# A change to a kernel

A Trainium2 kernel in raw Bass. Each change is traced through the code before it is run; then its result is given, and at the end why.

## The inputs

From the reference program:

~~~python
kernel_name = 'mk_adaln_attn_ffn_d1_seqx_r8_47e517'
~~~

The reference program's inputs, by name, type and shape:

~~~text
x: float32 [4, 256, 256]
fside_BxSxS_0: float32 [4, 256, 256]
cond_512: float32 [4, 64]
L0_cond_w: float32 [256]
L0_cond_u: float32 [256]
L0_attn_W_K: float32 [16, 128, 256]
L0_attn_W_Q: float32 [16, 128, 256]
L0_attn_W_V: float32 [16, 128, 256]
L0_attn_W_O: float32 [256, 2048]
L0_cond2_w: float32 [256]
L0_cond2_u: float32 [256]
L0_ffn_gate_w: float32 [8, 256]
L0_ffn_expert_w: float32 [8, 256, 256]
L0_ffn_expert_b: float32 [8, 256]
~~~

## The kernel

This version passes the check below. Parts that the changes do not touch are left out, as marked.

~~~python
import concourse.bass as bass
import concourse.mybir as mybir
from concourse.alu_op_type import AluOpType as ALU
ACT = mybir.ActivationFunctionType
AX = mybir.AxisListType
F32, F32R, F16 = mybir.dt.float32, mybir.dt.float32r, mybir.dt.float16
BF16, U32 = mybir.dt.bfloat16, mybir.dt.uint32
P = 128
B, T, C = 4, 256, 256
TD = 64
H, DH = 16, 128
E = 8
CB = C // P
N = B * T
PAIR = 2 * T
NPAIR = B // 2
GROUPS, GH = 4, 4
HEADS = NPAIR * GH
TB = PAIR // P
SLOT = CB * GH * DH
SLOT_Q, SLOT_K, SLOT_V, SLOT_O = range(4)
EXPERT_SLOTS = (SLOT_V, SLOT_Q, SLOT_K, SLOT_O)
SCALE = float(DH) ** -0.5
MASKED = -1e10
LIFT = 2.0 ** 15
PROJ_AHEAD = TB + 2
PROJ_GROUP = HEADS * 2 + NPAIR * TB
UNITS_GROUP = HEADS * 2
ZO_GROUP = HEADS + NPAIR * CB
COND1_DVE, COND1_ACT, COND1_POOL = (17, 15), 4, (5, 7)
GATE_STEPS = 3 + 4 * TB
COND2_DVE, COND2_ACT, COND2_POOL = 15, 3, 7
def head_plan(group):
    proj, zo = 0, (1 + CB if group == "first" else 0)
    steps = []
    for p in range(NPAIR):
        for h in range(GH):
            last_pair = group == "last" and p == NPAIR - 1
            step = {"p": p, "h": h, "hd": p * GH + h}
            step["next_qk"] = not (last_pair and h == GH - 1)
            if step["next_qk"]:
                step["q"] = proj
                proj += 1
                step["k"] = proj
                proj += 1
            step["v"] = []
            chunks = ([[], [], [0, 1], [2, 3]] if group == "first" else [[0], [], [1], [2, 3]]) if p == 0 else [[], [], [0, 1], [2, 3]]
            if not last_pair:
                for t in chunks[h]:
                    step["v"].append((t, proj))
                    proj += 1
            step["o"] = []
            if h == 1 and not (group == "first" and p == 0):
                for c in range(CB):
                    step["o"].append((c, zo))
                    zo += 1
            step["prev"] = not (group == "first" and p == 0 and h == 0)
            step["prev_h"], step["prev_p"] = (h - 1) % GH, p if h else 1 - p
            step["prev_units"] = [2 * step["hd"] - 2, 2 * step["hd"] - 1] if step["prev"] else []
            step["z"] = zo
            zo += step["prev"]
            steps.append(step)
    return steps
FIRST, MIDDLE, LAST = head_plan("first"), head_plan("middle"), head_plan("last")
PROJ_TOTAL = PROJ_AHEAD + PROJ_GROUP * (GROUPS - 1) + max(s["k"] for s in LAST if s["next_qk"]) + 1
def zo_base(g):
    return ZO_GROUP * g - 1 - CB
ZO_UNITS = zo_base(GROUPS)
ZO_TOTAL = ZO_UNITS + 1
ZO_X0 = zo_base(GROUPS - 1) + LAST[GH + 1]["o"][-1][1] + 1
def proj_base(g):
    return PROJ_GROUP * g + PROJ_AHEAD
def proj_bank(i):
    return i % 3
def zo_bank(i):
    return (i + zo_base(0)) % 2
def last_event(plan, p, kind):
    return max(e for s in plan if s["p"] == p for _, e in s[kind])
def build(nc, ctx, ap):
    def sb(name, shape, dt):
        return ctx.enter_context(nc.sbuf_tensor(name, shape, dt))
    def sem(name):
        return ctx.enter_context(nc.semaphore(name))
# ... lines 84 to 88 left out
    expert_b = sb("expert_b", [E, C], F32)
    identf = sb("identf", [P, P], F32)
    ident16 = sb("ident16", [P, P], F16)
    identb = sb("identb", [P, P], BF16)
# ... lines 93 to 96 left out
    tdec = sb("tdec", [P, B], F32)
    tout = sb("tout", [P, B], F32)
    ew = sb("ew", [P, 2, CB], F32)
    decay = sb("decay", [P, 2, CB, B], F32)
    tiles = sb("tiles", [P, 2, 7, CB, T], F32)
    ratio2 = sb("ratio2", [P, CB, N], F32)
    y2 = sb("y2", [P, CB, N], F32)
    y_hi = sb("y_hi", [P, CB, N], F32R)
    y_lo = sb("y_lo", [P, CB, N], F32R)
# ... lines 106 to 121 left out
    z_lo = sb("z_lo", [P, GH, PAIR], F32R)
    logit = sb("logit", [P, TB, E], F32)
    best = sb("best", [P, TB, E], F32)
    besti = sb("besti", [P, TB, E], U32)
    bestf = sb("bestf", [P, TB, E], F32)
    gap = sb("gap", [P, TB], F32)
    gw2 = sb("gw2", [P, TB], F32)
    gw1 = sb("gw1", [P, TB], F32)
    gsec = sb("gsec", [P, TB, E], F32)
    gates = sb("gates", [P, NPAIR, TB, E], F32)
    gatesT = tiles[0:E, 0, 2:2 + NPAIR].rearrange("e p c n -> e p (c n)")
    acc = fT[:, :, :].rearrange("p c (k o) -> p (c k) o", o=C)
    def ps(name, dt=F32):
        return ctx.enter_context(nc.psum_tensor(name, [P, 512 if dt == F32 else 1024], dt))
    psA = [ps("psA0"), ps("psA1"), ps("psA2")]
    psS = [ps("psS0"), ps("psS1")]
    psT = ps("psT", F16)
    psZ = [ps("psZ0"), ps("psZ1")]
    psE = [psA[0], psA[1], psZ[0], psZ[1]]
    psG = psA[2]
    psB = psS
    in_small, in_f0, in_x0, in_f1, in_x1, in_late = (sem(f"in_{n}") for n in ("small", "f0", "x0", "f1", "x1", "late"))
    raw_v, raw_qk, raw_o = sem("raw_v"), sem("raw_qk"), sem("raw_o")
    consts = sem("consts")
    const_step = sem("const_step")
    pre_dve, pre_act = sem("pre_dve"), sem("pre_act")
    c1_dve, c1_act, c1_pool = ([sem(f"c1_{n}{k}") for k in range(2)] for n in ("dve", "act", "pool"))
    c2_dve, c2_act, c2_pool = sem("c2_dve"), sem("c2_act"), sem("c2_pool")
    yhi_done, ylo_done = sem("yhi_done"), sem("ylo_done")
    whi_v, whi_qk, whi_o = sem("whi_v"), sem("whi_qk"), sem("whi_o")
    wlo_v, wlo_qk, wlo_o = sem("wlo_v"), sem("wlo_qk"), sem("wlo_o")
    projected, proj_hi, proj_lo = sem("projected"), sem("proj_hi"), sem("proj_lo")
    scored, topped, ntopped, exped = sem("scored"), sem("topped"), sem("ntopped"), sem("exped")
    summed, recipd, halved_hi, halved = sem("summed"), sem("recipd"), sem("halved_hi"), sem("halved")
    transposed, pT_ready = sem("transposed"), sem("pT_ready")
    zo_done, z_hi_done, zo_read = sem("zo_done"), sem("z_hi_done"), sem("zo_read")
    sigmoid2, y2_done, y2hi_done, y2lo_done = (sem(n) for n in ("sigmoid2", "y2_done", "y2hi_done", "y2lo_done"))
    logits_done, gate_step, gate_soft, gates_done = (sem(n) for n in ("logits_done", "gate_step", "gate_soft", "gates_done"))
    gT_done, gT_copied, based, base_copied = (sem(n) for n in ("gT_done", "gT_copied", "based", "base_copied"))
    expert_done, expert_half, expert_read, stored = (sem(n) for n in ("expert_done", "expert_half", "expert_read", "stored"))
    block = ctx.enter_context(nc.Block())
    @block.sync
    def _(sp):
        sp.dma_start(wu[:], ap["wu"]).then_inc(in_small, 16)
        sp.dma_start(temb[:], ap["temb"].partition_broadcast(P)).then_inc(in_small, 16)
        sp.dma_start(fT[:, :, 0:PAIR], ap["fT"][:, :, 0:PAIR]).then_inc(in_f0, 16)
        sp.dma_start(xT[:, :, 0:PAIR], ap["xT"][:, :, 0:PAIR]).then_inc(in_x0, 16)
        def load(g):
            if g:
                sp.wait_ge(wlo_v, g)
            sp.dma_start(raw[:, SLOT_V], ap["weights"][g, :, SLOT_V]).then_inc(raw_v, 16)
            if g:
                sp.wait_ge(wlo_qk, g * GH)
            sp.dma_start(raw[:, SLOT_Q:SLOT_K + 1], ap["weights"][g, :, SLOT_Q:SLOT_K + 1]).then_inc(raw_qk, 16)
            if g:
                sp.wait_ge(wlo_o, g)
            sp.dma_start(raw[:, SLOT_O], ap["weights"][g, :, SLOT_O]).then_inc(raw_o, 16)
        load(0)
        sp.dma_start(fT[:, :, PAIR:N], ap["fT"][:, :, PAIR:N]).then_inc(in_f1, 16)
        sp.dma_start(xT[:, :, PAIR:N], ap["xT"][:, :, PAIR:N]).then_inc(in_x1, 16)
        sp.dma_start(gate_w[:], ap["gate_w"]).then_inc(in_late, 16)
        sp.dma_start(expert_b[:], ap["expert_b"]).then_inc(in_late, 16)
        for g in range(1, GROUPS + 1):
            load(g)
        for k in range(NPAIR * TB):
            sp.wait_ge(expert_read, (k // TB) * 4 * TB + 3 * TB + k % TB + 1)
            sp.dma_start(ap["out"][k * P:(k + 1) * P, :], acc[:, k, :]).then_inc(stored, 16)
        sp.wait_ge(stored, 16 * NPAIR * TB)
    EK, EUK, EKV, DF, DB, NF, NB = range(7)
    VCOPY = tiles[:, 1, 6]
    def keys(b):
        return fT[:, :, bass.ds(b * T, T)] if not isinstance(b, int) else fT[:, :, b * T:(b + 1) * T]
    def cols(t, b):
        return t[:, :, bass.ds(b * T, T)] if not isinstance(b, int) else t[:, :, b * T:(b + 1) * T]
    def col(t, b):
        return t[:, bass.ds(b, 1)] if not isinstance(b, int) else t[:, b:b + 1]
    def dec(w, c, b):
        d = decay[:, w, c]
        return (d[:, bass.ds(b, 1)] if not isinstance(b, int) else d[:, b:b + 1]).to_broadcast([P, T])
    def steps_of(b, w):
        if w == 0:
            k = b % 2
            n = b // 2
            return (lambda i: tiles[:, k, i]), (c1_dve[k], c1_act[k], c1_pool[k]), (n * COND1_DVE[0], n * COND1_ACT, n * COND1_POOL[0])
        return (lambda i: tiles[:, 0, i]), (c2_dve, c2_act, c2_pool), (b * COND2_DVE, b * COND2_ACT, b * COND2_POOL)
    def sum_on_pool(b, w):
        return w == 1 or b >= 2
    def cond_dve(dve, b, w):
        tile, (done, act, pool), (d0, a0, p0) = steps_of(b, w)
        f = keys(b)
        if w == 0 and b >= 2:
            dve.wait_ge(done, d0)
            dve.wait_ge(act, a0)
            dve.wait_ge(pool, p0)
            dve.wait_ge(yhi_done, b - 1)
            dve.wait_ge(ylo_done, b - 1)
        if w == 1:
            dve.wait_ge(c1_dve[0], sum(COND1_DVE))
            dve.wait_ge(c1_dve[1], sum(COND1_DVE))
            dve.wait_ge(yhi_done, B)
            dve.wait_ge(ylo_done, B)
            if not isinstance(b, int) or b > 0:
                dve.wait_ge(done, d0)
                dve.wait_ge(pool, p0)
        if w == 0:
            dve.wait_ge(in_f0 if b < 2 else in_f1, 16)
        dve.tensor_scalar(tile(EK), f, 30.0, None, ALU.min).then_inc(done, 1)
        for c in range(CB):
            dve.tensor_scalar(tile(EUK)[:, c], f[:, c], wu[:, 2 * w + 1, c:c + 1], 30.0, ALU.add, ALU.min).then_inc(done, 1)
        yield
        dve.wait_ge(act, a0 + 1)
        for c in range(CB):
            dve.tensor_tensor_scan(tile(DF)[:, c], dec(w, c, b), tile(EK)[:, c], 0.0, ALU.mult, ALU.add).then_inc(done, 1)
        for c in range(CB):
            dve.tensor_tensor_scan(tile(DB)[:, c][:, ::-1], dec(w, c, b), tile(EK)[:, c][:, ::-1], 0.0, ALU.mult, ALU.add).then_inc(done, 1)
        yield
        dve.wait_ge(pool, p0 + 1)
        for c in range(CB):
            dve.tensor_tensor_scan(tile(NF)[:, c], dec(w, c, b), tile(EKV)[:, c], 0.0, ALU.mult, ALU.add).then_inc(done, 1)
        for c in range(CB):
            dve.tensor_tensor_scan(tile(NB)[:, c][:, ::-1], dec(w, c, b), tile(EKV)[:, c][:, ::-1], 0.0, ALU.mult, ALU.add).then_inc(done, 1)
        yield
        n = d0 + 11
        if not sum_on_pool(b, w):
            dve.wait_ge(done, d0 + 7)
            dve.tensor_tensor(tile(DF), tile(DF), tile(DB), ALU.add).then_inc(done, 1)
            dve.wait_ge(pool, p0 + 2)
            dve.wait_ge(done, d0 + 12)
            dve.tensor_tensor(tile(DF), tile(DF), tile(EUK), ALU.add).then_inc(done, 1)
            yield
            n += 2
            dve.wait_ge(done, n)
        else:
            dve.wait_ge(pool, p0 + 4)
        if w == 0:
            dve.wait_ge(act, a0 + 4)
            dve.scalar_tensor_tensor(tile(DF), tile(DF), 1e-8, tile(EK), ALU.max, ALU.mult).then_inc(done, 1)
        else:
            dve.tensor_scalar(tile(DF), tile(DF), 1e-8, None, ALU.max).then_inc(done, 1)
        dve.wait_ge(done, n + 1)
        dve.reciprocal(tile(DB)[:, 0], tile(DF)[:, 0]).then_inc(done, 1)
        yield
        dve.reciprocal(tile(DB)[:, 1], tile(DF)[:, 1]).then_inc(done, 1)
        yield
        dve.wait_ge(pool, p0 + (7 if sum_on_pool(b, w) else 5))
        dve.wait_ge(done, n + 3)
        y = tile(NB) if w == 0 else cols(ratio2, b)
        dve.scalar_tensor_tensor(y, tile(NF), col(tout, b), tile(DB), ALU.mult, ALU.mult).then_inc(done, 1)
        yield
    def cond_act(act, b, w):
        tile, (dve, done, pool), (d0, a0, p0) = steps_of(b, w)
        act.wait_ge(dve, d0 + 1)
        act.activation(tile(EK), tile(EK), ACT.Exp).then_inc(done, 1)
        if w == 1:
            act.activation(VCOPY, keys(b), ACT.Copy).then_inc(done, 1)
        act.wait_ge(dve, d0 + 3)
        act.activation(tile(EUK), tile(EUK), ACT.Exp).then_inc(done, 1)
        yield
        if w == 0:
            act.wait_ge(in_x0 if b < 2 else in_x1, 16)
            act.wait_ge(dve, d0 + 7)
            act.wait_ge(pool, p0 + 2)
            act.activation(tile(EK), cols(xT, b), ACT.Exp, scale=-1.0).then_inc(done, 1)
            act.wait_ge(done, a0 + 3)
            act.activation(tile(EK), tile(EK), ACT.Copy, bias=1.0).then_inc(done, 1)
            yield
            act.wait_ge(dve, d0 + COND1_DVE[b // 2])
            act.activation(cols(y_hi, b), tile(NB), ACT.Copy).then_inc(yhi_done, 1)
            yield
    def cond_pool(pool, b, w):
        tile, (dve, act, done), (d0, a0, p0) = steps_of(b, w)
        f = keys(b) if w == 0 else VCOPY
        if w == 1:
            pool.wait_ge(act, a0 + 2)
        pool.wait_ge(act, a0 + 1)
        pool.tensor_tensor(tile(EKV), tile(EK), f, ALU.mult).then_inc(done, 1)
        pool.wait_ge(act, a0 + 2 + w)
        pool.tensor_tensor(tile(EUK), tile(EUK), tile(EK), ALU.subtract).then_inc(done, 1)
        yield
        n = p0 + 2
        if sum_on_pool(b, w):
            pool.wait_ge(dve, d0 + 7)
            pool.tensor_tensor(tile(DF), tile(DF), tile(DB), ALU.add).then_inc(done, 1)
            pool.wait_ge(done, n + 1)
            pool.tensor_tensor(tile(DF), tile(DF), tile(EUK), ALU.add).then_inc(done, 1)
            n += 2
            yield
        pool.wait_ge(dve, d0 + 11)
        pool.tensor_tensor(tile(NF), tile(NF), tile(NB), ALU.add).then_inc(done, 1)
        pool.wait_ge(done, p0 + 2)
        pool.tensor_tensor(tile(EKV), tile(EUK), f, ALU.mult).then_inc(done, 1)
        pool.wait_ge(done, n + 2)
        pool.tensor_tensor(tile(NF), tile(NF), tile(EKV), ALU.add).then_inc(done, 1)
        yield
        if w == 0:
            if b == 1:
                return
            pool.wait_ge(yhi_done, b + 1)
            pool.tensor_tensor(cols(y_lo, b), tile(NB), cols(y_hi, b).bitcast(F32), ALU.subtract).then_inc(ylo_done, 1)
            yield
    def weights_of(kind, h=None):
        if kind == "qk":
            return lambda t: t[:, SLOT_Q:SLOT_K + 1, :, h * DH:(h + 1) * DH]
        return lambda t: t[:, SLOT_V if kind == "v" else SLOT_O]
    @block.gpsimd
    def _(pool):
        pool.memset(identf[:], 0.0).then_inc(const_step, 1)
        pool.memset(ident16[:], 0.0).then_inc(const_step, 1)
        pool.memset(identb[:], 0.0).then_inc(const_step, 1)
        pool.memset(negmask[:], 0.0).then_inc(const_step, 1)
        pool.wait_ge(const_step, 4)
        for m in (identf, ident16, identb):
            pool.affine_select(out=m[:], in_=m[:], compare_op=ALU.not_equal, fill=1.0, base=0,
                               pattern=[[-1, P]], channel_multiplier=1).then_inc(consts, 1)
        pool.affine_select(out=negmask[:], in_=negmask[:], compare_op=ALU.is_ge, fill=MASKED, base=0,
                           pattern=[[-1, P]], channel_multiplier=1).then_inc(consts, 1)
        pool.memset(pT[:, :, :, 0:P].bitcast(F32), 0.0).then_inc(consts, 1)
        for e in range(E):
            pool.memset(iota[:, e:e + 1], float(e)).then_inc(consts, 1)
        def refill(kind, g, h=None):
            view = weights_of(kind, h)
            hi, lo = {"v": (whi_v, wlo_v), "qk": (whi_qk, wlo_qk), "o": (whi_o, wlo_o)}[kind]
            pool.wait_ge(hi, (g * GH + h if kind == "qk" else g) + 1)
            pool.tensor_tensor(view(w_lo), view(raw), view(w_hi).bitcast(F32), ALU.subtract).then_inc(lo, 1)
        c = [cond_pool(pool, b, 0) for b in range(B)]
        next(c[0])
        next(c[1])
        next(c[0])
        refill("v", 0)
        next(c[0])
        next(c[1])
        refill("qk", 0, 0)
        refill("qk", 0, 1)
        next(c[2])
        next(c[3])
        refill("qk", 0, 2)
        next(c[2])
        next(c[2])
        refill("qk", 0, 3)
        next(c[3])
        next(c[2])
        next(c[3])
        next(c[3])
        def group(g):
            if not isinstance(g, int):
                for _ in cond_pool(pool, g, 1):
                    pass
            refill("o", g)
            refill("v", g + 1)
            refill("qk", g + 1, 0)
            refill("qk", g + 1, 1)
            if isinstance(g, int) and g == 0:
                for _ in cond_pool(pool, 0, 1):
                    pass
            refill("qk", g + 1, 2)
            refill("qk", g + 1, 3)
# ... lines 378 to 382 left out
    def _(act):
# ... lines 384 to 389 left out
        def refill(kind, g, h=None, freed=None):
            view = weights_of(kind, h)
            landed, hi = {"v": (raw_v, whi_v), "qk": (raw_qk, whi_qk), "o": (raw_o, whi_o)}[kind]
            act.wait_ge(landed, g * 16 + 16)
            if freed is not None:
                act.wait_ge(*freed)
            act.activation(view(w_hi), view(raw), ACT.Copy).then_inc(hi, 1)
        def project_hi(out, i, bank):
            act.wait_ge(projected, i + 1)
            act.activation(out, psA[bank][:], ACT.Copy).then_inc(proj_hi, 1)
        c = [cond_act(act, b, 0) for b in range(B)]
        next(c[0])
# ... lines 402 to 419 left out
        def transposed_copy(g, k):
            act.wait_ge(transposed, g * UNITS_GROUP + k + 1)
            act.activation(pT[:, k % 2, :, P:4 * P], psT[:, 0:6 * P].rearrange("p (a n) -> p a n", a=2),
                           ACT.Copy).then_inc(pT_ready, 1)
        def z_high(h, i, bank):
            act.wait_ge(zo_done, i + 1)
            act.activation(z_hi[:, h], psZ[bank][:], ACT.Copy, scale=1.0 / LIFT).then_inc(z_hi_done, 1)
        def group(g, plan, extra):
            for s in plan:
                hd, par = s["hd"], (s["hd"] + 1) % 2
                if s["prev"]:
                    transposed_copy(g, s["prev_units"][0])
                act.wait_ge(ntopped, g * HEADS + hd + 1)
                for k in (0, 1):
                    act.activation(prob[:, k, 0:P], psS[k][:, 0:P], ACT.Exp, scale=SCALE,
                                   bias=ntop[:, k, 0:1], accum_out=ssum[:, k, 0:1])
                    act.activation(prob[:, k, P:3 * P], psS[k][:, 2 * P:4 * P], ACT.Exp, scale=SCALE,
                                   bias=ntop[:, k, 1:2], accum_out=ssum[:, k, 1:2]).then_inc(exped, 1)
                if s["next_qk"]:
                    project_hi(qk_hi[:, par, 0], proj_base(g) + s["q"], proj_bank(s["q"]))
                if s["next_qk"]:
                    project_hi(qk_hi[:, par, 1], proj_base(g) + s["k"], proj_bank(s["k"]))
                if s["prev"]:
                    transposed_copy(g, s["prev_units"][1])
                for f in extra.get((s["p"], s["h"], "a"), ()):
                    f()
                def z():
                    if s["prev"]:
                        z_high(s["prev_h"], zo_base(g) + s["z"], zo_bank(s["z"]))
                if s["h"] == 0:
                    z()
                for t, i in s["v"]:
                    project_hi(v_hi[:, 1 - s["p"], t], proj_base(g) + i, proj_bank(i))
                if s["h"]:
                    z()
                for f in extra.get((s["p"], s["h"], "c"), ()):
                    f()
        def extras(g, plan):
            first = isinstance(g, int) and g == 0
            c2 = cond_act(act, g, 1)
            out = {
                (1, 0, "a"): [lambda: refill("v", g + 1, freed=(projected, proj_base(g) + last_event(plan, 0, "v") + 1))],
                (1, 0, "c"): [lambda: refill("qk", g + 1, 0, (projected, proj_base(g) + plan[3]["k"] + 1))],
                (1, 1, "a"): [lambda: refill("qk", g + 1, 1, (projected, proj_base(g) + plan[4]["k"] + 1))],
                (1, 2, "a"): [lambda: refill("qk", g + 1, 2, (projected, proj_base(g) + plan[5]["k"] + 1))],
                (1, 3, "a"): [lambda: refill("qk", g + 1, 3, (projected, proj_base(g) + plan[6]["k"] + 1))],
            }
            if first:
                out[(0, 0, "a")] = [lambda: next(c[2])]
                out[(0, 0, "c")] = [lambda: next(c[3])]
                out[(0, 1, "a")] = [lambda: next(c[2])]
                out[(0, 2, "c")] = [lambda: next(c[3])]
                out[(1, 0, "a")].append(lambda: next(c2))
            else:
                out[(0, 0, "a")] = [lambda: next(c2)]
                out[(0, 2, "a")] = [lambda: refill("o", g, freed=(zo_done, zo_base(g) + MIDDLE[1]["o"][-1][1] + 1))]
            if plan is LAST:
                out[(1, 1, "c")] = [lambda: y2_sigmoid(0), lambda: y2_sigmoid(1)]
                out[(1, 2, "c")] = [lambda: y2_hi(0), lambda: y2_hi(1)]
            return out
        def y2_sigmoid(b):
            act.wait_ge(zo_read, ZO_X0 if b < 2 else ZO_TOTAL + CB)
            act.activation(cols(y2, b), cols(xT, b), ACT.Sigmoid).then_inc(sigmoid2, 1)
        def y2_hi(b):
            act.wait_ge(y2_done, b + 1)
            act.wait_ge(projected, proj_base(GROUPS - 1) + LAST[2]["k"] + 1 if b < 2 else PROJ_TOTAL)
            act.activation(cols(y_hi, b), cols(y2, b), ACT.Copy).then_inc(y2hi_done, 1)
        group(0, FIRST, extras(0, FIRST))
        with act.Fori(1, GROUPS - 1) as g:
            group(g, MIDDLE, extras(g, MIDDLE))
        group(GROUPS - 1, LAST, extras(GROUPS - 1, LAST))
        def gate_softmax(p):
            act.wait_ge(gate_step, p * GATE_STEPS + 2 + 2 * TB)
            act.activation(gw2[:], gap[:], ACT.Sigmoid).then_inc(gate_soft, 1)
            act.activation(gw1[:], gap[:], ACT.Sigmoid, scale=-1.0).then_inc(gate_soft, 1)
        def copies(p):
            act.wait_ge(gT_done, p + 1)
            act.activation(gatesT[:, p], psG[0:E, :], ACT.Copy).then_inc(gT_copied, 1)
            for k in range(2):
                act.wait_ge(based, 2 * p + k + 1)
                act.activation(acc[:, p * TB + 2 * k:p * TB + 2 * k + 2],
                               psB[k][:].rearrange("p (a n) -> p a n", a=2), ACT.Copy).then_inc(base_copied, 1)
# ... lines 502 to 514 left out
    def _(dve):
        dve.wait_ge(in_small, 32)
        dve.tensor_reduce(tsum[:], temb[:], AX.X, ALU.add).then_inc(pre_dve, 1)
        dve.wait_ge(pre_act, 3)
        dve.tensor_scalar(tf[:], tf[:], 1.0, None, ALU.add).then_inc(pre_dve, 1)
        dve.wait_ge(pre_dve, 2)
        dve.reciprocal(tf[:], tf[:]).then_inc(pre_dve, 1)
        dve.wait_ge(pre_dve, 3)
        dve.tensor_scalar(tdec[:], tf[:], 0.5, 0.5, ALU.mult, ALU.add).then_inc(pre_dve, 1)
        dve.tensor_scalar(tout[:], tf[:], 0.2, 0.8, ALU.mult, ALU.add).then_inc(pre_dve, 1)
        dve.wait_ge(pre_dve, 5)
        for w in range(2):
            for c in range(CB):
                dve.tensor_scalar(decay[:, w, c], tdec[:], ew[:, w, c:c + 1], None, ALU.mult).then_inc(pre_dve, 1)
        dve.wait_ge(pre_dve, 9)
        def project_lo(out, hi, i, bank):
            dve.wait_ge(proj_hi, i + 1)
            dve.tensor_tensor(out, psA[bank][:], hi.bitcast(F32), ALU.subtract).then_inc(proj_lo, 1)
        c = [cond_dve(dve, b, 0) for b in range(B)]
        for b in (0, 1, 0, 1, 0, 0, 0, 0, 0, 1, 1, 1, 1, 1):
            next(c[b])
        dve.wait_ge(ylo_done, 1)
        dve.wait_ge(yhi_done, 2)
        dve.tensor_tensor(cols(y_lo, 1), tiles[:, 1, NB], cols(y_hi, 1).bitcast(F32), ALU.subtract).then_inc(ylo_done, 1)
        for t, stage in zip(range(TB), (2, 3, 2, 2)):
            project_lo(v_lo[:, 0, t], v_hi[:, 0, t], t, proj_bank(t))
            next(c[stage])
        for j in range(2):
            project_lo(qk_lo[:, 0, j], qk_hi[:, 0, j], TB + j, proj_bank(TB + j))
        def maxima(g, hd):
            for k in (0, 1):
                dve.wait_ge(scored, g * UNITS_GROUP + 2 * hd + k + 1)
                dve.tensor_reduce(top[:, k, 0:1], psS[k][:, 0:P], AX.X, ALU.max).then_inc(topped, 1)
                dve.tensor_reduce(top[:, k, 1:2], psS[k][:, 2 * P:4 * P], AX.X, ALU.max).then_inc(topped, 1)
            dve.wait_ge(topped, 4 * (g * HEADS + hd + 1))
            dve.tensor_scalar(ntop[:], top[:], -SCALE, None, ALU.mult).then_inc(ntopped, 1)
        def sums(g, hd):
            dve.wait_ge(exped, 2 * (g * HEADS + hd + 1))
            dve.tensor_scalar(ssmall[:], ssum[:], 1.0 / LIFT, None, ALU.mult).then_inc(summed, 1)
        def reciprocals(g, hd):
            dve.wait_ge(summed, g * HEADS + hd + 1)
            dve.reciprocal(rsum[:], ssmall[:]).then_inc(recipd, 1)
        ROWS = ((slice(0, P), 0), (slice(P, 3 * P), 1))
        def high_part(g, hd, k):
            if k == 0:
                dve.wait_ge(recipd, g * HEADS + hd + 1)
            if not (isinstance(g, int) and g == 0 and hd == 0):
                dve.wait_ge(transposed, g * UNITS_GROUP + 2 * hd + k - 1)
            for c, q in ROWS:
                dve.tensor_scalar(prob16[:, k, 0, c], prob[:, k, c], rsum[:, k, q:q + 1], None, ALU.mult).then_inc(halved_hi, 1)
        def low_part(g, hd, k):
            dve.wait_ge(halved_hi, 2 * (g * UNITS_GROUP + 2 * hd + k) + 2)
            for c, q in ROWS:
                dve.scalar_tensor_tensor(prob16[:, k, 1, c], prob[:, k, c], rsum[:, k, q:q + 1], prob16[:, k, 0, c],
                                         ALU.mult, ALU.subtract).then_inc(halved, 1)
        def add_output(p, c, i, bank):
            dve.wait_ge(zo_done, i + 1)
            dve.wait_ge(zo_read, i)
            x = xT[:, c, p * PAIR:(p + 1) * PAIR]
            dve.tensor_tensor(x, psZ[bank][:], x, ALU.add).then_inc(zo_read, 1)
        def z_low(h, n, bank):
            dve.wait_ge(z_hi_done, n)
            dve.scalar_tensor_tensor(z_lo[:, h], psZ[bank][:], 1.0 / LIFT, z_hi[:, h].bitcast(F32),
                                     ALU.mult, ALU.subtract).then_inc(zo_read, 1)
        def group(g, plan, extra):
            for s in plan:
                hd, par = s["hd"], (s["hd"] + 1) % 2
                maxima(g, hd)
                if hd > 1:
                    z_low((hd - 2) % GH, g * HEADS + hd - 1, zo_bank(plan[hd - 1]["z"]))
                elif not (isinstance(g, int) and g == 0):
                    z_low((hd - 2) % GH, g * HEADS + hd - 1, zo_bank(plan[hd - 1]["z"] if hd else -1))
                for f in extra.get((s["p"], s["h"], "m"), ()):
                    f()
                if s["next_qk"]:
                    project_lo(qk_lo[:, par, 0], qk_hi[:, par, 0], proj_base(g) + s["q"], proj_bank(s["q"]))
                sums(g, hd)
                if s["next_qk"]:
                    project_lo(qk_lo[:, par, 1], qk_hi[:, par, 1], proj_base(g) + s["k"], proj_bank(s["k"]))
                reciprocals(g, hd)
                high_part(g, hd, 0)
                high_part(g, hd, 1)
                low_part(g, hd, 0)
                low_part(g, hd, 1)
                outputs = [lambda c=c, i=i: add_output(1 - s["p"], c, zo_base(g) + i, zo_bank(i)) for c, i in s["o"]]
                for f in outputs[:1] + extra.get((s["p"], s["h"], "a"), []) + outputs[1:]:
                    f()
                for t, i in s["v"]:
                    project_lo(v_lo[:, 1 - s["p"], t], v_hi[:, 1 - s["p"], t], proj_base(g) + i, proj_bank(i))
                for f in extra.get((s["p"], s["h"], "c"), ()):
                    f()
        def extras(g, plan):
            c2 = cond_dve(dve, g, 1)
            n2 = lambda: next(c2)
            if isinstance(g, int) and g == 0:
                n0, n1 = lambda: next(c[2]), lambda: next(c[3])
                out = {(0, 0, "m"): [n1], (0, 0, "a"): [n0], (0, 0, "c"): [n0],
                       (0, 1, "m"): [n0, n1], (0, 1, "a"): [n1], (0, 2, "m"): [n1], (0, 2, "a"): [n1],
# ... lines 613 to 617 left out
            if plan is LAST:
                out[(1, 2, "a")] = [lambda: y2_product(0), lambda: y2_product(1)]
                out[(1, 3, "a")] = [lambda: y2_lo(0), lambda: y2_lo(1)]
            return out
        def y2_product(b):
            dve.wait_ge(sigmoid2, b + 1)
            dve.wait_ge(c2_dve, (b + 1) * COND2_DVE)
            dve.tensor_tensor(cols(y2, b), cols(y2, b), cols(ratio2, b), ALU.mult).then_inc(y2_done, 1)
        def y2_lo(b):
            dve.wait_ge(y2hi_done, b + 1)
            dve.tensor_tensor(cols(y_lo, b), cols(y2, b), cols(y_hi, b).bitcast(F32), ALU.subtract).then_inc(y2lo_done, 1)
        group(0, FIRST, extras(0, FIRST))
        with dve.Fori(1, GROUPS - 1) as g:
# ... lines 631 to 633 left out
        def gate(p):
            n = [p * GATE_STEPS]
            def step(ins):
                n[0] += 1
                ins.then_inc(gate_step, 1)
            dve.wait_ge(logits_done, p + 1)
            if p:
# ... lines 641 to 658 left out
        def add_experts(j):
# ... lines 660 to 665 left out
            for e in range(2):
                if e:
                    dve.wait_ge(expert_half, j + 1)
                ins = dve.scalar_tensor_tensor(a, psE[j % 4][:, e * C:(e + 1) * C], gates[:, p, t, 2 * slot + e:2 * slot + e + 1],
                                               a, ALU.mult, ALU.add)
                ins.then_inc(expert_read if e else expert_half, 1)
        gate(0)
        z_low(GH - 1, GROUPS * HEADS, zo_bank(ZO_GROUP))
        work = {1: [lambda c=c: add_output(1, c, ZO_TOTAL + c, zo_bank(ZO_GROUP + 1 + c)) for c in range(CB)],
                3: [lambda: y2_product(2), lambda: y2_product(3)],
                6: [lambda: y2_lo(2), lambda: y2_lo(3)], 10: [lambda: gate(1)]}
        for j in range(8 * TB):
            add_experts(j)
# ... lines 679 to 681 left out
    def _(pe):
        def three(out, pairs, start=True, stop=True):
            n = len(pairs)
            for k, ((ah, al), (bh, bl)) in enumerate(pairs):
                pe.matmul(out, ah, bh, start=start and k == 0, stop=False)
                pe.matmul(out, ah, bl, start=False, stop=False)
                ins = pe.matmul(out, al, bh, start=False, stop=stop and k == n - 1)
            return ins
        def both(hi, lo, *index):
            return hi[index], lo[index]
        def bank_free(i):
            if not (isinstance(i, int) and i < 3):
                pe.wait_ge(proj_lo, i - 2)
        def project_qk(j, h, p, i, bank):
            bank_free(i)
            three(psA[bank][:], [(both(w_hi, w_lo, slice(None), SLOT_Q + j, c, slice(h * DH, (h + 1) * DH)),
                                  both(y_hi, y_lo, slice(None), c, slice(p * PAIR, (p + 1) * PAIR)))
                                 for c in range(CB)]).then_inc(projected, 1)
        def project_v(t, p, i, bank):
            bank_free(i)
            k = p * PAIR + t * P
            three(psA[bank][:], [(both(y_hi, y_lo, slice(None), c, slice(k, k + P)),
                                  both(w_hi, w_lo, slice(None), SLOT_V, c)) for c in range(CB)]).then_inc(projected, 1)
        def scores(g, k, par):
            b = k % 2
            if not (isinstance(g, int) and g * UNITS_GROUP + k < 2):
                pe.wait_ge(exped, g * UNITS_GROUP + k - 1)
            for q in range(2):
                out, tokens = psS[b][:, q * T:(q + 1) * T], slice(b * T + q * P, b * T + q * P + P)
                keys_hi, keys_lo = (t[:, par, 1, b * T:(b + 1) * T] for t in (qk_hi, qk_lo))
                pe.matmul(out, qk_hi[:, par, 0, tokens], keys_hi, start=True, stop=False)
                pe.matmul(out, qk_hi[:, par, 0, tokens], keys_lo, start=False, stop=False)
                pe.matmul(out[:, q * P:(q + 1) * P], identb[:], negmask[:], start=False, stop=False)
                ins = pe.matmul(out, qk_lo[:, par, 0, tokens], keys_hi, start=False, stop=True)
            ins.then_inc(scored, 1)
        def transposes(g, k):
            u = k % 2
            pe.wait_ge(halved, 2 * (g * UNITS_GROUP + k + 1))
            if not (isinstance(g, int) and g * UNITS_GROUP + k < 1):
                pe.wait_ge(pT_ready, g * UNITS_GROUP + k)
            for part in range(2):
                for n, c in enumerate((2, 0, 1)):
                    o = (part * 3 + n) * P
                    ins = pe.transpose(psT[:, o:o + P], prob16[:, u, part, c * P:(c + 1) * P], ident16[:])
            ins.then_inc(transposed, 1)
        def zo_free(i):
            if not (isinstance(i, int) and i < 2):
                pe.wait_ge(zo_read, i - 1)
        def values(n, h, p, i, bank):
            zo_free(i)
            for b in range(2):
                pe.wait_ge(pT_ready, n + b + 1)
                ins = three(psZ[bank][:, b * T:(b + 1) * T],
                            [(both(v_hi, v_lo, slice(None), p, 2 * b + kb, slice(h * DH, (h + 1) * DH)),
                              (pT[:, b, 0, (1 - kb) * T:(2 - kb) * T], pT[:, b, 1, (1 - kb) * T:(2 - kb) * T]))
                             for kb in range(2)])
            ins.then_inc(zo_done, 1)
        def output(c, i, bank):
            zo_free(i)
            pe.wait_ge(zo_read, i - c)
            three(psZ[bank][:], [(both(w_o_hi, w_o_lo, slice(None), h, slice(c * P, (c + 1) * P)),
                                  both(z_hi, z_lo, slice(None), h)) for h in range(GH)]).then_inc(zo_done, 1)
        w_o_hi = w_hi[:, SLOT_O].rearrange("p c n -> p (c n)").rearrange("p (h n) -> p h n", h=GH)
        w_o_lo = w_lo[:, SLOT_O].rearrange("p c n -> p (c n)").rearrange("p (h n) -> p h n", h=GH)
        pe.wait_ge(wlo_v, 1)
        for t in range(TB):
            pe.wait_ge(yhi_done, t // 2 + 1)
            pe.wait_ge(ylo_done, t // 2 + 1)
            project_v(t, 0, t, proj_bank(t))
        pe.wait_ge(wlo_qk, 1)
        for j in range(2):
            project_qk(j, 0, 0, TB + j, proj_bank(TB + j))
        pe.wait_ge(consts, 5 + E)
        def group(g, plan):
            for s in plan:
                p, h, par = s["p"], s["h"], s["hd"] % 2
                units = [2 * s["hd"], 2 * s["hd"] + 1]
                if s["hd"]:
                    pe.wait_ge(proj_lo, proj_base(g) + plan[s["hd"] - 1]["k"] + 1)
                elif isinstance(g, int) and g == 0:
                    pe.wait_ge(proj_lo, PROJ_AHEAD)
                else:
                    pe.wait_ge(proj_lo, proj_base(g) - PROJ_GROUP + MIDDLE[-1]["k"] + 1)
                nh, np_ = (h + 1) % GH, (p if h < GH - 1 else 1 - p)
                ng = g if s["hd"] < HEADS - 1 else g + 1
                for k in units:
                    scores(g, k, par)
                if s["prev"]:
                    transposes(g, s["prev_units"][0])
                if s["next_qk"]:
                    pe.wait_ge(wlo_qk, ng * GH + nh + 1)
                    if isinstance(g, int) and g == 0 and p == 0 and h == GH - 1:
                        pe.wait_ge(yhi_done, 4)
                        pe.wait_ge(ylo_done, 4)
                    project_qk(0, nh, np_, proj_base(g) + s["q"], proj_bank(s["q"]))
                if s["next_qk"]:
                    project_qk(1, nh, np_, proj_base(g) + s["k"], proj_bank(s["k"]))
                if s["prev"]:
                    transposes(g, s["prev_units"][1])
                if not s["next_qk"]:
                    logits(0)
                for c, i in s["o"]:
                    pe.wait_ge(wlo_o, g + (1 if p == 1 else 0))
                    output(c, zo_base(g) + i, zo_bank(i))
                def z():
                    if s["prev"]:
                        values(g * UNITS_GROUP + s["prev_units"][0], s["prev_h"], s["prev_p"],
                               zo_base(g) + s["z"], zo_bank(s["z"]))
                if h == 0:
                    z()
                for t, i in s["v"]:
                    if isinstance(g, int) and g == 0 and p == 0:
                        pe.wait_ge(yhi_done, 3 + t // 2)
                        pe.wait_ge(ylo_done, 3 + t // 2)
                    pe.wait_ge(wlo_v, g + 1 + p)
                    project_v(t, 1 - p, proj_base(g) + i, proj_bank(i))
                if h:
                    z()
        def logits(p):
            pe.wait_ge(in_late, 32)
            pe.wait_ge(y2_done, 2 * p + 2)
            if p == 0:
                pe.wait_ge(proj_lo, PROJ_TOTAL)
            else:
                pe.wait_ge(gT_copied, p)
            for t in range(TB):
                for c in range(CB):
                    n = p * PAIR + t * P
                    ins = pe.matmul(psG[:, t * E:(t + 1) * E], y2[:, c, n:n + P], gate_w[:, c], start=c == 0, stop=c == CB - 1)
            ins.then_inc(logits_done, 1)
        def gates_turn(p):
            pe.wait_ge(gates_done, p + 1)
            if p:
                pe.wait_ge(gT_copied, p)
            for t in range(TB):
                ins = pe.transpose(psG[0:E, t * P:(t + 1) * P], gates[:, p, t], identf[:])
            ins.then_inc(gT_done, 1)
        def base(p):
            pe.wait_ge(gT_copied, p + 1)
# ... lines 821 to 824 left out
            for k in range(2):
                for tt in range(2):
                    t = 2 * k + tt
                    n = p * PAIR + t * P
                    for c in range(CB):
                        o = psB[k][:, tt * C + c * P:tt * C + (c + 1) * P]
                        pe.matmul(o, gatesT[:, p, t * P:(t + 1) * P], expert_b[:, c * P:(c + 1) * P], start=True, stop=False)
                        ins = pe.matmul(o, xT[:, c, n:n + P], identf[:], start=False, stop=True)
                ins.then_inc(based, 1)
        def experts(j):
            p, slot, t = j // (4 * TB), j // TB % 4, j % TB
            if j >= 4:
                pe.wait_ge(expert_read, j - 3)
            elif j < 2:
                pe.wait_ge(proj_lo, PROJ_TOTAL)
            else:
# ... lines 841 to 877 left out
    def channels_first(a):
        return np.ascontiguousarray(a.reshape(N, CB, P).transpose(2, 1, 0))
    def by_channel(a):
        return a.reshape(a.shape[0], CB, P).transpose(2, 1, 0)
# ... lines 882 to 901 left out
def kernel(**inputs):
# ... lines 903 to 908 left out
    aps = {n: nc.dram_tensor("in_" + n, a.shape, F32, kind="ExternalInput").ap() for n, a in arrays.items()}
    aps["out"] = nc.dram_tensor("out", (N, C), F32, kind="ExternalOutput").ap()
# ... lines 911 to 915 left out
~~~

## The check

Each version is built for the chip and then run in the instruction-level simulator with its race detector on. The run must end, and the outputs must be finite and agree with the reference within bounds. A version can fail by a data race, a semaphore race, a deadlock, NaN or inf, wrong values, a read of memory that it has not written, or a refusal by the build. The simulator fills memory that was never written with NaN and refuses most reads of bytes that still belong to an earlier tile. The race detector takes semaphore waits and drains, with what follows from them, as order. Queue order serves between TensorE's matmuls and transposes, except in the row-tile case below; on another engine it does not order a compute instruction's write after an earlier compute instruction's read, whatever the distance. It also counts as data races, when nothing orders them, two engines on one PSUM bank and 32-partition quadrant, reads included; two matmuls from different row tiles of one tiling mode into one bank and quadrant; and two Pool instructions in which different Q7 cores both read or both write the same 16 partitions, the cores being counted from each operand's start partition. A wait on an engine's compute instruction covers its earlier compute instructions. Most reads of SBUF or PSUM bytes last written under another tensor's name are refused, padding included.

## Change 1, to the kernel above

~~~diff
--- before.py
+++ after.py
@@ -27,7 +27,8 @@
 PROJ_GROUP = HEADS * 2 + NPAIR * TB
 UNITS_GROUP = HEADS * 2
 ZO_GROUP = HEADS + NPAIR * CB
-COND1_DVE, COND1_ACT, COND1_POOL = (17, 15), 4, (5, 7)
+SUMS = ("vector", "tensor", "gpsimd", "gpsimd")
+COND1_DVE, COND1_ACT, COND1_POOL = (17, 15, 15, 15), 4, (5, 3, 7, 7)
 GATE_STEPS = 3 + 4 * TB
 COND2_DVE, COND2_ACT, COND2_POOL = 15, 3, 7
 def head_plan(group):
@@ -137,6 +138,7 @@
     psS = [ps("psS0"), ps("psS1")]
     psT = ps("psT", F16)
     psZ = [ps("psZ0"), ps("psZ1")]
+    psSum = psS
     psE = [psA[0], psA[1], psZ[0], psZ[1]]
     psG = psA[2]
     psB = psS
@@ -146,6 +148,7 @@
     const_step = sem("const_step")
     pre_dve, pre_act = sem("pre_dve"), sem("pre_act")
     c1_dve, c1_act, c1_pool = ([sem(f"c1_{n}{k}") for k in range(2)] for n in ("dve", "act", "pool"))
+    summed_pe = sem("summed_pe")
     c2_dve, c2_act, c2_pool = sem("c2_dve"), sem("c2_act"), sem("c2_pool")
     yhi_done, ylo_done = sem("yhi_done"), sem("ylo_done")
     whi_v, whi_qk, whi_o = sem("whi_v"), sem("whi_qk"), sem("whi_o")
@@ -202,10 +205,10 @@
         if w == 0:
             k = b % 2
             n = b // 2
-            return (lambda i: tiles[:, k, i]), (c1_dve[k], c1_act[k], c1_pool[k]), (n * COND1_DVE[0], n * COND1_ACT, n * COND1_POOL[0])
+            return (lambda i: tiles[:, k, i]), (c1_dve[k], c1_act[k], c1_pool[k]), (n * COND1_DVE[k], n * COND1_ACT, n * COND1_POOL[k])
         return (lambda i: tiles[:, 0, i]), (c2_dve, c2_act, c2_pool), (b * COND2_DVE, b * COND2_ACT, b * COND2_POOL)
-    def sum_on_pool(b, w):
-        return w == 1 or b >= 2
+    def sums_on(b, w):
+        return SUMS[b] if w == 0 else "gpsimd"
     def cond_dve(dve, b, w):
         tile, (done, act, pool), (d0, a0, p0) = steps_of(b, w)
         f = keys(b)
@@ -216,8 +219,8 @@
             dve.wait_ge(yhi_done, b - 1)
             dve.wait_ge(ylo_done, b - 1)
         if w == 1:
-            dve.wait_ge(c1_dve[0], sum(COND1_DVE))
-            dve.wait_ge(c1_dve[1], sum(COND1_DVE))
+            dve.wait_ge(c1_dve[0], sum(COND1_DVE[0::2]))
+            dve.wait_ge(c1_dve[1], sum(COND1_DVE[1::2]))
             dve.wait_ge(yhi_done, B)
             dve.wait_ge(ylo_done, B)
             if not isinstance(b, int) or b > 0:
@@ -242,7 +245,8 @@
             dve.tensor_tensor_scan(tile(NB)[:, c][:, ::-1], dec(w, c, b), tile(EKV)[:, c][:, ::-1], 0.0, ALU.mult, ALU.add).then_inc(done, 1)
         yield
         n = d0 + 11
-        if not sum_on_pool(b, w):
+        numerator, denominator = tile(NF), tile(DF)
+        if sums_on(b, w) == "vector":
             dve.wait_ge(done, d0 + 7)
             dve.tensor_tensor(tile(DF), tile(DF), tile(DB), ALU.add).then_inc(done, 1)
             dve.wait_ge(pool, p0 + 2)
@@ -251,11 +255,14 @@
             yield
             n += 2
             dve.wait_ge(done, n)
+        elif sums_on(b, w) == "gpsimd":
+            dve.wait_ge(pool, p0 + 4)
         else:
-            dve.wait_ge(pool, p0 + 4)
+            denominator, numerator = (bank[:].rearrange("p (c n) -> p c n", c=CB) for bank in psSum)
+            dve.wait_ge(summed_pe, 1)
         if w == 0:
             dve.wait_ge(act, a0 + 4)
-            dve.scalar_tensor_tensor(tile(DF), tile(DF), 1e-8, tile(EK), ALU.max, ALU.mult).then_inc(done, 1)
+            dve.scalar_tensor_tensor(tile(DF), denominator, 1e-8, tile(EK), ALU.max, ALU.mult).then_inc(done, 1)
         else:
             dve.tensor_scalar(tile(DF), tile(DF), 1e-8, None, ALU.max).then_inc(done, 1)
         dve.wait_ge(done, n + 1)
@@ -263,10 +270,13 @@
         yield
         dve.reciprocal(tile(DB)[:, 1], tile(DF)[:, 1]).then_inc(done, 1)
         yield
-        dve.wait_ge(pool, p0 + (7 if sum_on_pool(b, w) else 5))
+        if sums_on(b, w) == "tensor":
+            dve.wait_ge(summed_pe, 2)
+        else:
+            dve.wait_ge(pool, p0 + (7 if sums_on(b, w) == "gpsimd" else 5))
         dve.wait_ge(done, n + 3)
         y = tile(NB) if w == 0 else cols(ratio2, b)
-        dve.scalar_tensor_tensor(y, tile(NF), col(tout, b), tile(DB), ALU.mult, ALU.mult).then_inc(done, 1)
+        dve.scalar_tensor_tensor(y, numerator, col(tout, b), tile(DB), ALU.mult, ALU.mult).then_inc(done, 1)
         yield
     def cond_act(act, b, w):
         tile, (dve, done, pool), (d0, a0, p0) = steps_of(b, w)
@@ -285,7 +295,7 @@
             act.wait_ge(done, a0 + 3)
             act.activation(tile(EK), tile(EK), ACT.Copy, bias=1.0).then_inc(done, 1)
             yield
-            act.wait_ge(dve, d0 + COND1_DVE[b // 2])
+            act.wait_ge(dve, d0 + COND1_DVE[b])
             act.activation(cols(y_hi, b), tile(NB), ACT.Copy).then_inc(yhi_done, 1)
             yield
     def cond_pool(pool, b, w):
@@ -299,7 +309,12 @@
         pool.tensor_tensor(tile(EUK), tile(EUK), tile(EK), ALU.subtract).then_inc(done, 1)
         yield
         n = p0 + 2
-        if sum_on_pool(b, w):
+        if sums_on(b, w) == "tensor":
+            pool.wait_ge(done, p0 + 2)
+            pool.tensor_tensor(tile(EKV), tile(EUK), f, ALU.mult).then_inc(done, 1)
+            yield
+            return
+        if sums_on(b, w) == "gpsimd":
             pool.wait_ge(dve, d0 + 7)
             pool.tensor_tensor(tile(DF), tile(DF), tile(DB), ALU.add).then_inc(done, 1)
             pool.wait_ge(done, n + 1)
@@ -314,8 +329,6 @@
         pool.tensor_tensor(tile(NF), tile(NF), tile(EKV), ALU.add).then_inc(done, 1)
         yield
         if w == 0:
-            if b == 1:
-                return
             pool.wait_ge(yhi_done, b + 1)
             pool.tensor_tensor(cols(y_lo, b), tile(NB), cols(y_hi, b).bitcast(F32), ALU.subtract).then_inc(ylo_done, 1)
             yield
@@ -347,9 +360,9 @@
         next(c[0])
         next(c[1])
         next(c[0])
+        next(c[1])
         refill("v", 0)
         next(c[0])
-        next(c[1])
         refill("qk", 0, 0)
         refill("qk", 0, 1)
         next(c[2])
@@ -531,7 +544,7 @@
             dve.wait_ge(proj_hi, i + 1)
             dve.tensor_tensor(out, psA[bank][:], hi.bitcast(F32), ALU.subtract).then_inc(proj_lo, 1)
         c = [cond_dve(dve, b, 0) for b in range(B)]
-        for b in (0, 1, 0, 1, 0, 0, 0, 0, 0, 1, 1, 1, 1, 1):
+        for b in (0, 1, 0, 1, 0, 0, 0, 0, 0, 1, 1, 1, 1):
             next(c[b])
         dve.wait_ge(ylo_done, 1)
         dve.wait_ge(yhi_done, 2)
@@ -743,6 +756,14 @@
                                   both(z_hi, z_lo, slice(None), h)) for h in range(GH)]).then_inc(zo_done, 1)
         w_o_hi = w_hi[:, SLOT_O].rearrange("p c n -> p (c n)").rearrange("p (h n) -> p h n", h=GH)
         w_o_lo = w_lo[:, SLOT_O].rearrange("p c n -> p (c n)").rearrange("p (h n) -> p h n", h=GH)
+        pe.wait_ge(consts, 1)
+        for bank, parts, scans in ((0, (DF, DB, EUK), 7), (1, (NF, NB, EKV), 11)):
+            pe.wait_ge(c1_dve[1], scans)
+            pe.wait_ge(c1_pool[1], 2 + bank)
+            for k, part in enumerate(parts):
+                ins = pe.matmul(psSum[bank][:], identf[:], tiles[:, 1, part].rearrange("p c n -> p (c n)"),
+                                start=k == 0, stop=k == len(parts) - 1)
+            ins.then_inc(summed_pe, 1)
         pe.wait_ge(wlo_v, 1)
         for t in range(TB):
             pe.wait_ge(yhi_done, t // 2 + 1)
@@ -752,6 +773,7 @@
         for j in range(2):
             project_qk(j, 0, 0, TB + j, proj_bank(TB + j))
         pe.wait_ge(consts, 5 + E)
+        pe.wait_ge(c1_dve[1], COND1_DVE[1])
         def group(g, plan):
             for s in plan:
                 p, h, par = s["p"], s["h"], s["hd"] % 2
~~~

### Trace

1. The hunks in order:
   - Constants: `SUMS` is new; `COND1_DVE = (17, 15, 15, 15)` and `COND1_POOL = (5, 3, 7, 7)`.
   - `psSum = psS` gives the two score banks a further use.
   - `summed_pe` is a new semaphore.
   - `steps_of` bases are indexed by `k`; `sums_on` replaces `sum_on_pool`.
   - `cond_dve`: sums of the constants by parity; a "tensor" branch that takes numerator and denominator from PSUM; waits on `summed_pe` 1 and 2.
   - `cond_act`: the last wait is `d0 + COND1_DVE[b]`.
   - `cond_pool`: a "tensor" branch with one product into `EKV`, then a return; the old `b == 1` return goes.
   - Pool order: `next(c[1])` moves before `refill("v", 0)`.
   - Vector order: one `1` fewer.
   - PE: six identity matmuls into `psS`, and a wait on `c1_dve[1]` before the groups.

2. Vector counts for b=1. `EK` gives 1, `EUK` 2 and 3, `DF` scans 4 and 5, `DB` scans 6 and 7, `NF` scans 8 and 9, `NB` scans 10 and 11. The clamp-multiply gives 12, the reciprocals 13 and 14, the product 15. With n = 11 the waits are 12 and 14, both reachable. For b=3, d0 = 15 and the end is 30 = `sum(COND1_DVE[1::2])`. For the even pair, 17 + 15 = 32. ScalarE waits 17, 15, 32, 30 for b = 0 to 3. These counts agree.

3. Pool counts. b=0 gives 5 increments (`EKV`, `EUK`, `NF`, `EKV`, `NF`), so b=2 starts at 5. b=1 gives `EKV` 1, `EUK` 2, `EKV` 3, so b=3 starts at 3. The b=3 wait `dve.wait_ge(pool, p0)` is for 3. No count is out of step.

4. Generator steps. On Vector, b=1 now yields after the `EUK` ops, the `DF`/`DB` scans, the `NF`/`NB` scans, each reciprocal and the product: six. The tuple `(0, 1, 0, 1, 0, 0, 0, 0, 0, 1, 1, 1, 1)` holds six ones and seven zeros, and b=0 has seven yields. On Pool, `c[1]` is advanced twice and has two yields. `StopIteration` cannot arise here.

5. PE operands. `identf` is F32 [128,128], and the moving tile `tiles[:, 1, part]` is CB*T = 512 F32 columns, so one output is 2 KiB, one bank. `consts` 1 is the `affine_select` on `identf`, the first one issued with that semaphore. The start flag clears the bank on the first of three matmuls and the rest accumulate, as the Trainium skill's PSUM page describes. The Vector reads take one tensor from PSUM and one from SBUF, within that page's limit of one PSUM tensor input.

6. Do Vector and PE meet in one bank? Bank 0 is read after `summed_pe` 1, which follows its last matmul; PE then writes bank 1. Bank 1 is read after 2. The score matmuls come after `pe.wait_ge(c1_dve[1], COND1_DVE[1])`, i.e. 15, the final product. Both banks are released before reuse.

7. Do the SBUF inputs of the matmuls stay put? `DF` is overwritten by increment 12, after `summed_pe` 1. `DB` is overwritten by the reciprocals, after that too. `EUK` is written by Pool at 2, and PE waits for `c1_pool[1]` >= 2. `NB` is overwritten after `summed_pe` 2. b=3 starts its writes after `c1_dve[1]` 15, hence after both sums. On the PE side these hold.

8. The removed order in `cond_pool`. For b=1 the old path passed `pool.wait_ge(dve, d0 + 11)` before `pool.tensor_tensor(tile(EKV), tile(EUK), f, ALU.mult)`. The new branch has only `pool.wait_ge(done, p0 + 2)`, which is Pool's own count. `EKV` has readers on Vector: the scans `tile(NF)[:, c] ... tile(EKV)[:, c]` and the reversed `NB` ones, increments 8 to 11 of `c1_dve[1]`, behind `dve.wait_ge(pool, p0 + 1)`. Is the overwrite held until those reads end?

9. Looking for another order. Pool runs `next(c[0])`, `next(c[1])`, `next(c[0])`, `next(c[1])`. The third waits for `c1_dve[0]` >= 11, the b=0 scans, in Vector's fifth step. Then the b=1 overwrite runs. Vector runs the b=1 `NF`/`NB` scans only in its tenth step, after all of b=0. So nothing Pool has waited for covers `c1_dve[1]` 8 to 11. Its other waits for b=1 are `act` 1 and 2, which rest on `c1_dve[1]` 1 and 3.

10. The other direction. Before its b=1 scans, Vector has waited for `c1_pool[0]` 5 and `c1_pool[1]` 1. The fifth b=0 increment is issued before Pool's second b=1 product, so it says nothing about that product having completed. `yhi_done` and `ylo_done` are not waited for before the scans. Neither direction is ordered.

11. What follows in time. Pool is free to write `EUK*f` into tile 1's `EKV` once `c1_dve[0]` reaches 11 and its b=0 ops finish, while Vector still has two b=0 sums, the clamp, two reciprocals and a product to do. The last of those itself waits for Pool's b=0 total of 5. The scans could then read the bonus term in place of `exp(k)*f`, giving finite but wrong numerators. The unordered pair exists on every schedule.

12. Deadlock check. PE waits for `c1_dve[1]` 7 and 11 and `c1_pool[1]` 2 and 3 before its first projection. Those rest on the inputs, ScalarE's exponentials and Pool ops before `refill("v", 0)`. Vector's b=0 chain needs no PE result, and Vector's projection subtractions come later. No cycle is seen in the printed lines; some ScalarE order there is left out.

13. `summed_pe` and `c1_pool[1]` each have one incrementing engine, so no semaphore race appears. The unordered write of `EKV` against the four b=1 scans is present whatever the timing. Wrong values would be a consequence seen at the output, later than the detector's finding. The forecast is a data race on `tiles[:, 1, EKV]` between Pool and Vector.

Verdict before the run: it fails with a data race (chance of passing: 3 in 100).

### Result

The version failed with a data race.

~~~text
RaceCondition: Single-core race (core 0)
READ(tiles) without proper synchronization with prior op WRITE(tiles) which is Pool instruction #30, but this READ is only synchronized with Pool instructions through #29.
Prior Instruction I-147 :  PL TensorTensor wait:S[c1_pool1]>=2 out=[dt.float32@tiles_set+4608:[[7168, 128], [1, 512]]] in=[dt.float32@tiles_set+4096:[[7168, 128], [1, 512]], dt.float32@fT_set+256:[[2048, 128], [1024, 2], [1, 256]]] op=AluOpType.mult  update:S[c1_pool1]++1
Current Instruction I-1074 : DVE TensorScalarPtr wait:S[c1_pool1]>=1 out=[dt.float32@tiles_set+6144:[[7168, 128], [1, 256]]] in=[dt.float32@decay_set+1:[[16, 128], [0, 256]], 0, dt.float32@tiles_set+4608:[[7168, 128], [1, 256]]] op0=AluOpType.mult reverse0=False op1=AluOpType.add reverse1=False apply_transpose=False is_tensor_scalar_addr=False is_scalar_tensor_tensor=True is_tensor_tensor_scan=True negate_second_output=False  update:S[c1_dve1]++1
~~~

## Trying a fix

Steps 8 to 10 found this fault. Pool instruction #30, I-147, writes `EKV` of tile 1 behind `S[c1_pool1]>=2`; the scan I-1074, waiting only for `S[c1_pool1]>=1`, reads it. The repair must hold that write until `c1_dve[1]` reaches 11.

~~~diff
--- before.py
+++ after.py
@@ -311,4 +311,5 @@
         n = p0 + 2
         if sums_on(b, w) == "tensor":
+            pool.wait_ge(dve, d0 + 11)
             pool.wait_ge(done, p0 + 2)
             pool.tensor_tensor(tile(EKV), tile(EUK), f, ALU.mult).then_inc(done, 1)
~~~

Count 11 of `c1_dve[1]` comes after all four scans that read `EKV`, so the product can no longer overlap them. Those scans need Pool's first b=1 product and its five b=0 increments, all issued before the new wait, so no cycle appears in the printed lines. No count changes. What remains is the left-out ScalarE order, now that Pool's weight refill and b=0 `y_lo` stand behind the wait, and a second fault such as PSUM use or rounding. Chance of passing: 88 in 100.

The patched version passed the check.

The pass confirms that the added wait cures the fault with no deadlock or second fault; the patched version was not run on a chip. The wait gives up overlap: the product, `refill("v", 0)` and b=0's `y_lo` now follow Vector's b=1 scans. The cause's "must hold that write" is too strong: a destination that no pending scan reads would also serve. Before the run, the claim of no cycle rested on the printed lines, with part of ScalarE's order left out; the pass settles it for this version.

## Why change 1 failed

The deciding rule, stated in the check's text and applied by the message, is that another engine's conflicting access must be covered by a wait or by what else follows from waits and drains; Pool's wait on its own count of 2 covers none of the four b=1 scans that read `EKV`. Before the change, `pool.wait_ge(dve, d0 + 11)` in the path for b=1 held the overwrite of `EKV` until those scans had ended.

On a chip, not run, harm is likely: the Trainium skill's architecture page calls unsynchronised access by independent engines a real hazard.

The trace in hindsight. The forecast was right, by the right cause. Step 8 found the dropped Vector wait; steps 9 and 10 decided it by showing neither direction ordered, and both hold. The result records the write before the read, the order step 11 described. Step 12 rested partly on left-out ScalarE order; the pass of the patched version, which keeps the PE waits and adds one on Pool, shows no deadlock. Step 5 words one point wrongly: the start flag clears the bank's written-bits, not its data, and the first matmul then overwrites its output. Its conclusion about the sums stands.

To carry over. When a new branch skips a cross-engine wait along with the work it guarded, check every buffer the branch still reads or writes for conflicting accesses on the other engine that this wait had covered.
